# A change to a kernel

A Trainium2 kernel in raw Bass for eight cores. Each change is traced through the code before it is run; then its result is given, and at the end why.

## The inputs

From the reference program:

~~~python
kernel_name = 'mk_recurrent_d1_jaxref_1024_a2216e'
def setup_inputs(seed: int = 0):
    np.random.seed(seed)
    _w = jnp.asarray
    def _L0_attn_setup():
        import jax, jax.numpy as jnp
        import numpy as np
        import math
        from functools import partial
        N_HEAD = 16
        CHUNK = 64
        key = jax.random.key(seed)
        ks = jax.random.split(key, 5)
        B, T, D = (4, 4096, 1024)
        s = 0.02
        return {'x': jax.random.normal(ks[0], (B, T, D), jnp.float32), 'Wq': jax.random.normal(ks[1], (D, D), jnp.float32) * s, 'Wk': jax.random.normal(ks[2], (D, D), jnp.float32) * s, 'Wv': jax.random.normal(ks[3], (D, D), jnp.float32) * s, 'Wo': jax.random.normal(ks[4], (D, D), jnp.float32) * s, 'alpha_raw': jnp.zeros((1, N_HEAD, 1, 1), jnp.float32), 'beta_raw': jnp.zeros((1, N_HEAD, 1, 1), jnp.float32)}
    _L0_attn_in = _L0_attn_setup()
    def _L0_ffn_setup():
        import math
        import jax, jax.numpy as jnp
        import numpy as np
        B, T, D = (4, 4096, 1024)
        H = 16
        HD = D // H
        CAP = int(4096 * 0.125)
        DFF = int(D * 4 * 2 / 3)
        EPS = 1e-06
        def rmsnorm(x, g):
            return x * jax.lax.rsqrt(jnp.mean(x * x, axis=-1, keepdims=True) + EPS) * g
        key = jax.random.key(seed)
        ks = jax.random.split(key, 9)
        s = lambda k, shape: jax.random.normal(k, shape, jnp.float32) * 0.02
        return {'x': jax.random.normal(ks[0], (B, T, D), jnp.float32), 'w_router': s(ks[1], (D,)), 'W_qkv': s(ks[2], (3 * D, D)), 'W_out': s(ks[3], (D, D)), 'g1': jnp.ones((D,), jnp.float32), 'g2': jnp.ones((D,), jnp.float32), 'W1': s(ks[4], (DFF, D)), 'W2': s(ks[5], (DFF, D)), 'W3': s(ks[6], (D, DFF))}
    _L0_ffn_in = _L0_ffn_setup()
    _d = {
        "L0_attn_x": _L0_attn_in["x"],
        "L0_attn_Wq": _L0_attn_in["Wq"],
        "L0_attn_Wk": _L0_attn_in["Wk"],
        "L0_attn_Wv": _L0_attn_in["Wv"],
        "L0_attn_Wo": _L0_attn_in["Wo"],
        "L0_attn_alpha_raw": _L0_attn_in["alpha_raw"],
        "L0_attn_beta_raw": _L0_attn_in["beta_raw"],
        "L0_ffn_w_router": _L0_ffn_in["w_router"],
        "L0_ffn_W_qkv": _L0_ffn_in["W_qkv"],
        "L0_ffn_W_out": _L0_ffn_in["W_out"],
        "L0_ffn_g1": _L0_ffn_in["g1"],
        "L0_ffn_g2": _L0_ffn_in["g2"],
        "L0_ffn_W1": _L0_ffn_in["W1"],
        "L0_ffn_W2": _L0_ffn_in["W2"],
        "L0_ffn_W3": _L0_ffn_in["W3"],
    }
    _x0 = _d["L0_attn_x"]
    _d["L0_attn_x"] = jax.random.normal(jax.random.fold_in(jax.random.key(seed), 1), (16, 2048, 1024), dtype=_x0.dtype)
    del _x0
    return _d
~~~

## The kernel

This version passes the check below. Parts that the changes do not touch are left out, as marked.

~~~python
from contextlib import ExitStack
import numpy as np
import concourse.bass as bass
import concourse.mybir as mybir
from concourse.bass_utils import run_bass_kernel_spmd
from concourse.bass_core_rust import IndirectOffsetOnAxis
F32 = mybir.dt.float32
BF16 = mybir.dt.bfloat16
I32 = mybir.dt.int32
U8 = mybir.dt.uint8
AF = mybir.ActivationFunctionType
ALU = mybir.AluOpType
# ... lines 13 to 15 left out
class Arena:
# ... lines 17 to 20 left out
    def mark(self):
        return self.off
    def reset(self, mark=0):
        self.off = mark
    def al(self, shape, dtype):
        sz = DTSZ[dtype]
        free = 1
        for d in shape[1:]:
            free *= d
        nb = free * sz
        off = (self.off + 127) & ~127
        assert off + nb <= self.nbytes, f"arena overflow: need {nb} at {off}, cap {self.nbytes}"
        self.off = off + nb
        v = self.ap[:, off:off + nb].bitcast(dtype)
        if len(shape) == 3:
            v = v.rearrange("p (a b) -> p a b", a=shape[1])
        elif len(shape) == 4:
            v = v.rearrange("p (a b c) -> p a b c", a=shape[1], b=shape[2])
        if shape[0] < 128:
            v = v[0:shape[0]]
        return v
class Signals:
# ... lines 43 to 48 left out
    def up(self, name, inst, by=1):
        inst.then_inc(self.sem[name], by)
        self.n[name] += by
    def mark(self, label, name):
        self.at[label] = (self.sem[name], self.n[name])
    def of(self, *label):
        return self.at.get(label, (None, 0))
# ... lines 56 to 58 left out
    def _call(self, *args, **kw):
        return self
# ... lines 61 to 69 stand in the diff
}
def build_program(cfg):
    T = cfg["T"]
    R = cfg["R"]
    D = 1024
    H = 16
    DH = 64
    C = 64
    NCH = T // C
    NT = T // 128
    CAP = T // 4
    NCAP = CAP // 128
# ... lines 82 to 89 stand in the diff
    nc = bass.Bass("TRN2", target_bir_lowering=False, detect_race_conditions=True)
    def ext(name, shape, dt=F32):
        return nc.dram_tensor(name, shape, dt, kind="ExternalInput").ap()
    def internal(name, shape, dt=F32):
        return nc.dram_tensor(name, shape, dt, kind="Internal").ap()
    x_in = ext("x", [R, T, D])
# ... lines 96 to 99 left out
    wqkvT_d = ext("wqkvT", [D, 3 * D])
    woutT_d = ext("woutT", [D, D])
    g12_d = ext("g12", [128, 2, D])
    w12_d = ext("w12", [KFF, 128, 8, 256])
    w3T_d = ext("w3T", [DFFP, D])
# ... lines 105 to 112 left out
    y_out = nc.dram_tensor("y", [R, T, D], F32, kind="ExternalOutput").ap()
    xnb_dram = internal("xnb_dram", [R, T, D], BF16)
    idx_dram = [internal(f"idx_dram{i}", [CAP, 1], I32) for i in range(R)]
# ... lines 116 to 122 stand in the diff
    w3b_dram = internal("w3b_dram", [DFFP, D], BF16)
    ctx = ExitStack()
    def sbf(n, s, d=F32):
        return ctx.enter_context(nc.sbuf_tensor(n, s, d))
    with ctx:
# ... lines 128 to 144 left out
        rstd_sb = [sbf(f"rstd_sb{i}", [128, NT]) for i in range(R)]
        nmr_sb = [sbf(f"nmr_sb{i}", [128, NT]) for i in range(R)]
# ... lines 147 to 150 left out
        rki32 = [sbf(f"rki32_{i}", [128, NT], I32) for i in range(R)]
        idx_sb = [sbf(f"idx_sb{i}", [128, NCAP], I32) for i in range(R)]
# ... lines 153 to 161 left out
        ar = Arena(AR[:], ARENA_KB * 1024)
        wk_sb = ar.al([128, 8, D], BF16)
        wv_sb = ar.al([128, 8, D], BF16)
        wq_sb = ar.al([128, 8, D], BF16)
        wo_sb = ar.al([128, 8, D], BF16)
        base = ar.mark()
        xnT = [ar.al([128, 8, 512], BF16) for _ in range(3)]
        qT_sb = [ar.al([128, NP, 512], BF16) for _ in range(2)]
# ... lines 170 to 196 left out
        tie_t = [ar.al([128, 128], BF16) for _ in range(2)]
        ar.reset(beside)
        xe_t = [ar.al([128, D], F32) for _ in range(4)]
# ... lines 200 to 213 stand in the diff
        qkT_sb = ar.al([128, 16, CAP], BF16)
# ... lines 215 to 246 stand in the diff
                    e.wait_ge(s, value)
        def rows(j):
            return slice(j * 128, (j + 1) * 128)
# ... lines 250 to 257 left out
        def over(cols8):
            return cols8.unsqueeze(2).to_broadcast([128, NP, C])
# ... lines 260 to 270 stand in the diff
                return []
            return {25: [(0, 0)], 26: [(0, 1)], 27: [(0, 2)], 28: [(0, 3)], 31: [(1, 0), (1, 1)]}.get(n, [])
        def load(e, name, out, in_, *label):
            sig.up(name, e.dma_start(out=out, in_=in_), 16)
            sig.mark(label, name)
# ... lines 276 to 280 left out
        def load_window(e, r, w):
            for j in range(4 * w, 4 * w + 4):
                e.wait_ge(*of("xnb stored", r, j))
            if w >= 3:
                e.wait_ge(*of("vproj mm", r, WIN * (w - 2) - 1))
            for kt in range(8):
                sig.up(f"w{w}", e.dma_start(out=xnT[w % 3][:, kt, :], in_=xnb_dram[r, cols(w), rows(kt)],
                                            transpose=True), 16)
            sig.mark(("xnT", r, w), f"w{w}")
# ... lines 290 to 292 left out
        def store_selected(e, r, qb):
            e.wait_ge(*of("p h", r, qb))
            load(e, f"xs{qb}", xsel_dram[r, rows(qb), :], x_t[qb][:], "xsel stored", r, qb)
            load(e, f"hs{qb % 2}", hb_dram[r, rows(qb), :], xnb_t[qb % 2][:], "h stored", r, qb)
        def load_index(e, r):
            e.wait_ge(*of("index", r))
# ... lines 299 to 328 stand in the diff
            if r:
# ... lines 330 to 345 stand in the diff
            for o in range(3):
                ff_slab(e, r, o)
            e.wait_ge(*of("f v mm", r, NCAP - 1, 1))
            for a in range(2):
                load(e, "qk1", wA_sb[:, :, cols(a)], wqkv[:, :, a, 1, :], "f wqk", r, 1)
            e.wait_ge(*of("f qk mm", r, 3, 1))
            load(e, "wou", wB_sb[:], woutb_dram.rearrange("(k p) o -> p k o", p=128), "wout", r)
# ... lines 353 to 360 stand in the diff
            load(e, "w32", w3_sb[1][0][:], w3[:, 0:16, cols(1)], "w3", r, 1, 0)
            for o in range(SLABS, KFF):
                ff_slab(e, r, o)
        def sync_program(e):
# ... lines 365 to 380 left out
            e.wait_ge(*of("score", 0, NT - 1))
            for j in range(4):
                load_x(e, 1, j)
            for n in range(NCH):
# ... lines 385 to 393 left out
                if n == 13:
                    load_index(e, 0)
# ... lines 396 to 401 stand in the diff
            for qb in range(NCAP):
                store_selected(e, 1, qb)
# ... lines 404 to 436 stand in the diff
            sig.mark(label, "po")
        def scale_kv(e, r, n):
# ... lines 439 to 451 left out
        def scale_E(e, r, j):
            w = 128 * (j % 4 + 1)
            e.wait_ge(*of("f rec", r, j))
            po_done(e.tensor_tensor(E_sb[j % 4][:, :, 0:w], E_sb[j % 4][:, :, 0:w],
# ... lines 456 to 469 stand in the diff
            sig.up("sc", e.indirect_dma_start(
                out=idx_dram[r], out_offset=IndirectOffsetOnAxis(rki32[r][:, j:j + 1], 0),
                in_=tok_sb[r][:, j:j + 1], in_offset=None, bounds_check=last, oob_is_err=False), 16)
            sig.mark(("index", r), "sc")
        def gather_rows(e, r, last):
            e.wait_ge(*of("idx", r))
            for qb in range(NCAP):
                if r:
                    e.wait_ge(*of("xsel stored", 0, qb))
                else:
                    e.wait_ge(*of("score", 1, NT - NCAP + qb))
                    e.wait_ge(*of("xnb", 1, NT - NCAP + qb))
                sig.up(f"xg{r}", e.indirect_dma_start(
                    out=x_t[qb][:], out_offset=None, in_=x_in.rearrange("r t d -> (r t) d"),
# ... lines 484 to 496 stand in the diff
            last_x = e.alloc_register("last_x")
            e.reg_mov(last_x, R * T - 1)
            for name, w, d in (("wk", wk_sb, wqkvT3_d[1]), ("wv", wv_sb, wqkvT3_d[2]),
                               ("wq", wq_sb, wqkvT3_d[0]), ("wo", wo_sb, woT_d)):
                sig.up(name, e.dma_start(out=w[:], in_=d.rearrange("(k p) o -> p k o", p=128)), 16)
                sig.mark((name,), name)
# ... lines 503 to 513 stand in the diff
                if n == 22:
                    gather_rows(e, 0, last_x)
# ... lines 516 to 518 left out
                if n == 30:
                    gather_rows(e, 1, last_x)
            barrier(e, "gpsimd", "feed forward")
# ... lines 522 to 539 stand in the diff
            sig.mark(label, "ac")
# ... lines 541 to 544 left out
        def inverse_root(e, key, out, tmp, in_, *label):
            e.wait_ge(*of(key, *label))
            ac_done(e.activation(tmp, in_, AF.Ln), key, "ln", *label)
            e.wait_ge(*of(key, "ln", *label))
# ... lines 549 to 552 left out
        def ln_rows(e, r, j):
            c = slice(j, j + 1)
            e.wait_ge(*of("nmr", r, j))
            if j >= 2:
                e.wait_ge(*of("xnb stored", r, j - 2))
            elif r:
                e.wait_ge(*of("xnb stored", 0, NT - 2 + j))
            ac_done(e.activation(xnb_t[j % 2][:], x_t[j % 4][:], AF.Identity, bias=nmr_sb[r][:, c],
                                 scale=rstd_sb[r][:, c]), "xnb", r, j)
# ... lines 562 to 577 left out
        def copy_s(e, r, m, nn):
            if m >= 2:
                e.wait_ge(*of("s stored", r, m - 2))
            ac_copy(e, ("s", r, m, nn), st_sb[m % 2][:, cols(nn)], VB, ("wo mm", r, m, nn))
        def copy_NL(e, r, n, li):
            out = NUL_sb[n % 2][(li + 1) % 2]
            ac_copy(e, ("L", r, n, li), out[:, 2, :, :], blk(L_B), ("L mm", r, n, li))
            if li < 4:
                ac_copy(e, ("N", r, n, li), out[:, 0, :, :], NU_B[:, :, 0, :], ("U mm", r, n, li))
            sig.mark(("NL", r, n, li), "ac")
        def copy_co(e, r, n):
            ac_copy(e, ("co", r, n), coT_sb[(n // 2) % 2][:, :, half(n % 2)], blk(VB), ("out mm", r, n))
        def ac_chunk(e, r, n):
            ahead = n + 1 < NCH
            tiles = ahead_of(n) if r == 0 else ()
# ... lines 593 to 608 stand in the diff
                ac_copy(e, ("Mn", r, n), Mn_sb[:], blk(GB), ("Mn mm", r, n))
            if tiles:
# ... lines 611 to 624 stand in the diff
                inverse_root(e, "p mean", prs_sb[:, qb, 5:6], prs_sb[:, qb, 4:5], prs_sb[:, qb, 3:4], b, qb)
            if r == 0 and n in SPREAD:
                q = SPREAD.index(n)
                if q == 0:
                    e.wait_ge(*of("counts", 0, NT - 1))
# ... lines 630 to 634 left out
            ac_copy(e, ("attnT", r, n), attnT_sb[:], blk(AB), ("attnT mm", r, n))
        def ac_chunks_end(e, r):
            copy_s(e, r, NT - 2, 1)
# ... lines 638 to 650 stand in the diff
                ac_done(e.activation(qkT_sb[:, 8 * a + hp, :], pb[0], AF.Copy, scale=1.0 if a else 0.125),
# ... lines 652 to 654 left out
            for j in range(NF + 3):
                if j < NF:
# ... lines 657 to 660 left out
                    elif r:
                        e.wait_ge(*of("gp stored", r - 1))
                    for i in range(2):
                        ac_done(e.activation(E_sb[j % 4][:, i, 0:w], pbW[1 + j % 2][:, 512 * i:512 * i + w], AF.Exp,
                                             bias=fmax_sb[j % 4][:, i:i + 1], accum_out=fsum_sb[j % 4][:, i:i + 1]),
# ... lines 666 to 671 left out
            for qb in range(NCAP):
# ... lines 673 to 676 left out
                ac_copy(e, ("f2 hT", r, qb), hT_sb[:, :, rows(qb)], tr_bank(qb), ("f2 mm", r, qb))
            for o in range(KFF):
                e.wait_ge(*of("w1 mm", r, o))
# ... lines 680 to 685 stand in the diff
        def scalar_program(e):
# ... lines 687 to 700 left out
            barrier(e, "scalar", "feed forward")
            ac_feed_forward(e, 0)
            ac_feed_forward(e, 1)
            barrier(e, "scalar", "second")
# ... lines 705 to 714 stand in the diff
            sig.mark(label, "dv")
        def statistics(e, bn, mv, ve, x, key, *label):
            for h in range(2):
                dv_done(e.bn_stats(bn[:, h, :], x[:, cols(h)]), key, "bn", *label)
            e.wait_ge(*of(key, "bn", *label))
            dv_done(e.bn_aggr(mv, bn.rearrange("p a b -> p (a b)")), key, "mv", *label)
            e.wait_ge(*of(key, "mv", *label))
# ... lines 722 to 725 left out
        def ln_score(e, r, j):
            if j >= 2:
                e.wait_ge(*of("score", r, j - 2))
            elif r:
                e.wait_ge(*of("score", 0, NT - 1))
# ... lines 731 to 736 left out
        def score_quarter(e, r, q):
# ... lines 738 to 752 left out
            elif r:
                e.wait_ge(*of("spread", 0, T // 512 - 1))
# ... lines 755 to 757 left out
        def count_before(e, r, j):
            mine = sc_sb[r][:, j:j + 1]
            e.wait_ge(*of("sbcast", r, T // 512 - 1))
# ... lines 761 to 774 left out
        def ranks(e, r):
            e.wait_ge(*of("counts", r, NT - 1))
# ... lines 777 to 790 left out
        def select_rows(e, r, qb):
# ... lines 792 to 795 left out
            if qb >= 2:
                e.wait_ge(*of("h stored", r, qb - 2))
            elif r:
                e.wait_ge(*of("h stored", 0, qb + 2))
            else:
                e.wait_ge(*of("xnb stored", 1, NT - 2 + qb))
# ... lines 802 to 814 left out
        def mask_G(e, r, n):
            e.wait_ge(*of("G mm", r, n))
            dv_done(e.tensor_tensor(NUL_sb[n % 2][0][:, 0:3:2, :, :].rearrange("p a h c -> p a (h c)"),
                                    GB.unsqueeze(1).to_broadcast([128, 2, 512]),
# ... lines 819 to 825 stand in the diff
            if li == 1:
                e.wait_ge(*of("ka", r, n))
            if li < 4:
                e.wait_ge(*of("N", r, n, li))
            dv_done(e.tensor_tensor(after, NU_B[:, :, 1, :], before, ALU.add), "U", r, n, li)
# ... lines 831 to 857 left out
        def beside_late(e, n):
# ... lines 859 to 869 left out
            if n == 24:
# ... lines 871 to 901 stand in the diff
                norm_k(e, r, n + 1)
            e.wait_ge(*of("s max", r, n))
# ... lines 904 to 927 stand in the diff
            for qb in range(NCAP):
# ... lines 929 to 953 left out
            for qb in range(NCAP):
                for nn in range(2):
                    e.wait_ge(*of("wout mm", r, qb, nn))
# ... lines 957 to 964 left out
            for o in range(KFF):
                e.wait_ge(*of("w2 mm", r, o))
                e.wait_ge(*of("silu", r, o))
                dv_done(e.tensor_tensor(gT_sb[:, o, :], pb[2 * (o % 2) + 1], su_sb[o % 2][:], ALU.mult), "gT", r, o)
# ... lines 969 to 973 left out
        def vector_program(e):
# ... lines 975 to 995 left out
            barrier(e, "vector", "feed forward")
            dv_feed_forward(e, 0)
            dv_feed_forward(e, 1)
            barrier(e, "vector", "second")
# ... lines 1000 to 1009 stand in the diff
            sig.mark(label, "pe")
        def products(e, out, lhsT, rhs, first, starts=(0,)):
# ... lines 1012 to 1031 left out
        def kproj(e, r, n, part):
            if part == 0:
                e.wait_ge(*of("wk"))
                e.wait_ge(*of("xnT", r, n // WIN))
                if n >= 2 and (n - 2) // WIN + 1 < NCH // WIN:
                    e.wait_ge(*of("q", r, (n - 2) // WIN + 1, (n - 2) % WIN))
# ... lines 1038 to 1040 left out
        def vproj(e, r, n, part):
            if part == 0:
                e.wait_ge(*of("wv"))
# ... lines 1044 to 1047 left out
                pe_done(inst, "vproj mm", r, n)
        def qproj(e, r, w, hp):
# ... lines 1050 to 1059 stand in the diff
            if n >= 2:
                e.wait_ge(*of("Mn", r, n - 1))
# ... lines 1062 to 1065 left out
        def level(e, r, n, li):
            tile = NUL_sb[n % 2][li % 2]
            N, U, L = [tile[:, a, :, :] for a in range(3)]
            e.wait_ge(*of("NL", r, n, li - 1))
            if li < 5:
                pe_done(products(e, blk(L_B), N, L, True), "L mm", r, n, li)
            if li:
                e.wait_ge(*of("U", r, n, li - 1))
            elif n:
                e.wait_ge(*of("U", r, n - 1, LV - 1))
            if li < 4:
                inst = products(e, NU_B, L, tile[:, 0:2, :, :].rearrange("p a h c -> p h a c"), True, (0, 4))
            else:
                inst = products(e, NU_B[:, :, 1, :], L, U, True, (0, 4))
            pe_done(inst, "U mm", r, n, li)
# ... lines 1081 to 1092 left out
        def scores(e, r, n):
            if n:
                e.wait_ge(*of("attnT", r, n - 1))
            e.wait_ge(*of("q", r, n // WIN, NP - 1))
# ... lines 1097 to 1116 left out
        def project_out(e, r, m, nn):
            n = 2 * m + 2 + nn
            e.wait_ge(*of("wo"))
            e.wait_ge(*of("co", r, min(n, NCH) - 1))
# ... lines 1121 to 1132 left out
        def pe_chunks_begin(e, r):
# ... lines 1134 to 1138 left out
                qproj(e, r, 0, hp)
            k_transposed(e, r, 0)
# ... lines 1141 to 1175 stand in the diff
        def pe_chunks_end(e, r):
            outputs(e, r, NCH - 1)
# ... lines 1178 to 1183 left out
        def f_v(e, r):
            e.wait_ge(*of("f hT", r))
            e.wait_ge(*of("f wv", r))
            for qb in range(NCAP):
                for nn in range(2):
# ... lines 1189 to 1191 left out
                    elif r:
                        e.wait_ge(*of("xp", r - 1, 1, max(0, g - 2)))
# ... lines 1194 to 1208 left out
        def f_scores(e, r, j):
# ... lines 1210 to 1214 left out
            else:
                e.wait_ge(*of("f v", r, NCAP - 1, 1))
# ... lines 1217 to 1224 left out
        def f_turn(e, r, j):
# ... lines 1226 to 1228 left out
            elif r:
                e.wait_ge(*of("xp", r - 1, 1, NCAP - 1))
# ... lines 1231 to 1247 left out
        def f_turn_h(e, r, qb):
            e.wait_ge(*of("f2 h", r, qb))
            if qb >= 2:
                e.wait_ge(*of("f2 hT", r, qb - 2))
# ... lines 1252 to 1254 left out
        def pe_feed_forward(e, r):
# ... lines 1256 to 1266 left out
            e.wait_ge(*of("wout", r))
# ... lines 1268 to 1279 left out
            e.wait_ge(*of("f2 hT", r, NCAP - 1))
            for o in range(KFF):
                w = w12_sb[o % SLABS]
                e.wait_ge(*of("w12", r, o))
                if o >= 2:
                    e.wait_ge(*of("silu", r, o - 2))
# ... lines 1286 to 1288 left out
                if o >= 2:
                    e.wait_ge(*of("gT", r, o - 2))
# ... lines 1291 to 1293 left out
            e.wait_ge(*of("gT", r, KFF - 1))
            for nn in range(2):
                for part in range(2):
                    e.wait_ge(*of("w3", r, nn, part))
                for qb in range(NCAP):
                    if nn:
                        e.wait_ge(*of("xp", r, 0, qb))
# ... lines 1301 to 1304 left out
        def tensor_program(e):
# ... lines 1306 to 1308 left out
                spread(e, 0, q, pb[q])
            pe_chunks_begin(e, 0)
# ... lines 1311 to 1320 stand in the diff
            pe_chunks_end(e, 1)
            barrier(e, "tensor", "end")
# ... lines 1323 to 1334 left out
def make_consts(T, CAP):
    import ml_dtypes
    C = 64
# ... lines 1338 to 1351 left out
def make_inputs_map(cfg, xshard, Wq, Wk, Wv, Wo, alpha_raw, beta_raw, w_router,
                    W_qkv, W_out, g1, g2, W1, W2, W3):
    T, R, DFFP = cfg["T"], cfg["R"], cfg["DFFP"]
    CAP = T // 4
    D = 1024
# ... lines 1357 to 1376 left out
_CFG = dict(T=2048, R=2, DFFP=2816)
# ... lines 1378 to 1384 left out
def kernel(L0_attn_x, L0_attn_Wq, L0_attn_Wk, L0_attn_Wv, L0_attn_Wo,
# ... lines 1386 to 1389 left out
    base = make_inputs_map(_CFG, x[0:2], L0_attn_Wq, L0_attn_Wk, L0_attn_Wv,
# ... lines 1391 to 1400 left out
~~~

## The check

Each version is built for the chip and then run in the instruction-level simulator with its race detector on. The run must end, and the outputs must be finite and agree with the reference within bounds. A version can fail by a data race, a semaphore race, a deadlock, NaN or inf, wrong values, a read of memory that it has not written, or a refusal by the build. The simulator fills memory that was never written with NaN and refuses most reads of bytes that still belong to an earlier tile. The race detector takes semaphore waits and drains, with what follows from them, as order. Queue order serves between TensorE's matmuls and transposes, except in the row-tile case below; on another engine it does not order a compute instruction's write after an earlier compute instruction's read, whatever the distance. It also counts as data races, when nothing orders them, two engines on one PSUM bank and 32-partition quadrant, reads included; two matmuls from different row tiles of one tiling mode into one bank and quadrant; and two Pool instructions in which different Q7 cores both read or both write the same 16 partitions, the cores being counted from each operand's start partition. A wait on an engine's compute instruction covers its earlier compute instructions. Most reads of SBUF or PSUM bytes last written under another tensor's name are refused, padding included.

## Change 1, to the kernel above

~~~diff
--- before.py
+++ after.py
@@ -61,9 +61,9 @@
 SEMS = {
     "sync": ["cs", "x0", "x1", "x2", "x3", "xb0", "xb1", "ix0", "ix1", "w0", "w1", "w2", "w3", "st0", "st1",
              "xs0", "xs1", "xs2", "xs3", "hs0", "hs1", "hT", "fwv", "qk0", "qk1", "xsel", "wou", "wf0", "wf1", "wf2", "wf3", "wf4",
-             "w30", "w31", "w32", "w33", "gp", "ex0", "ex1", "ex2", "ex3", "es0", "es1", "es2", "es3",
+             "w30", "w31", "w32", "w33", "ex0", "ex1", "ex2", "ex3", "eg0", "eg1", "eg2", "eg3", "es0", "es1", "es2", "es3",
              "ey0", "ey1", "ey2", "ey3"],
-    "gpsimd": ["po", "sc", "xg0", "xg1", "wk", "wv", "wq", "wo", "pc", "ga0", "ga1", "ga2", "ga3"],
+    "gpsimd": ["po", "sc", "xg0", "xg1", "wk", "wv", "wq", "wo", "pc", "gx0", "gx1", "gs0", "gs1", "gp"],
     "scalar": ["ac"],
     "vector": ["dv"],
     "tensor": ["pe"],
@@ -82,8 +82,7 @@
     DFFP = cfg["DFFP"]
     KFF = DFFP // 128
     NF = 4 * (H // 2)
-    SLABS = 5
-    GROUPS = NCH // 4 + 1
+    SLABS = 3
     NP = H // 2
     LV = 6
     WIN = 8
@@ -116,7 +115,7 @@
     xsel_dram = internal("xsel_dram", [R, CAP, D])
     hb_dram = internal("hb_dram", [R, CAP, D], BF16)
     s_dram = internal("s_dram", [R, T, D], BF16)
-    gp_dram = [internal(f"gp_dram{i}", [CAP, D]) for i in range(R)]
+    g_dram = internal("g_dram", [R, T, D])
     wqkvb_dram = internal("wqkvb_dram", [D, 3 * D], BF16)
     woutb_dram = internal("woutb_dram", [D, D], BF16)
     w12b_dram = internal("w12b_dram", [KFF, 128, 8, 256], BF16)
@@ -200,14 +199,14 @@
         g_t = [ar.al([128, D], F32) for _ in range(4)]
         se_t = [ar.al([128, D], BF16) for _ in range(4)]
         ar.reset(base)
-        xsel_sb = ar.al([128, NCAP, D], F32)
-        mk_z = ar.mark()
-        z_sb = ar.al([128, NCAP, D], F32)
-        mk_h = ar.mark()
         h_sb = ar.al([128, NCAP, D], BF16)
         hT_sb = ar.al([128, 8, CAP], BF16)
         mk_wA = ar.mark()
         wA_sb = ar.al([128, 8, D], BF16)
+        mk_x = ar.mark()
+        xsel_sb = ar.al([128, NCAP, D], F32)
+        mk_z = ar.mark()
+        z_sb = ar.al([128, NCAP, D], F32)
         mk_wB = ar.mark()
         wB_sb = ar.al([128, 8, D], BF16)
         mk_qk = ar.mark()
@@ -215,32 +214,34 @@
         ET_sb = [ar.al([128, 2, NCAP, 128], BF16) for _ in range(3)]
         mk_oT = ar.mark()
         oT_sb = ar.al([128, 8, CAP], BF16)
-        w12_sb = [ar.al([128, 8, 256], BF16) for _ in range(3)]
+        w12_sb = [ar.al([128, 8, 256], BF16) for _ in range(SLABS)]
         ar.reset(mk_z)
         vn_sb = ar.al([128, NCAP, D], BF16)
         E_sb = [ar.al([128, 2, CAP], BF16) for _ in range(4)]
-        ar.reset(mk_h)
-        su_sb = [ar.al([128, CAP], F32) for _ in range(2)]
         ar.reset(mk_qk)
         gT_sb = ar.al([128, KFF, CAP], BF16)
         ar.reset(mk_wA)
         w3a_sb = [ar.al([128, 16, 512], BF16)]
         ar.reset(mk_oT)
         w3a_sb.append(ar.al([128, KFF - 16, 512], BF16))
+        su_sb = [ar.al([128, CAP], F32)]
+        ar.reset(mk_x)
+        w3b_sb = [ar.al([128, 16, 512], BF16)]
         ar.reset(mk_wB)
-        w3b_sb = [ar.al([128, KFF - 16, 512], BF16)]
-        w12_sb += [ar.al([128, 8, 256], BF16) for _ in range(2)]
-        ar.reset(base)
-        w3b_sb.insert(0, ar.al([128, 16, 512], BF16))
+        w3b_sb.append(ar.al([128, KFF - 16, 512], BF16))
+        gate_t = [ar.al([128, D], F32) for _ in range(2)]
+        su_sb.append(ar.al([128, CAP], F32))
         w3_sb = (w3a_sb, w3b_sb)
         pbW = [ctx.enter_context(nc.psum_tensor(f"pbW{i}", [128, 1024], F32)) for i in range(4)]
         pb = [pbW[i // 2][:, (i % 2) * 512:(i % 2) * 512 + 512] for i in range(8)]
         sem = {n: ctx.enter_context(nc.semaphore("s_" + n)) for ns in SEMS.values() for n in ns}
         sig = Signals(sem)
         of = sig.of
-        def barrier(e, who, *key):
+        def passed(who, *key):
             for n in SEMS[who]:
                 sig.mark((*key, n), n)
+        def barrier(e, who, *key):
+            passed(who, *key)
             for n in sem:
                 s, value = of(*key, n)
                 if value > 0:
@@ -260,11 +261,19 @@
         NU_B = pbW[0][:].rearrange("p (h a c) -> p h a c", h=NP, a=2)
         L_B, S_B = pb[2], pb[3]
         KB, VB, GB, AB = pb[4], pb[5], pb[6], pb[7]
+        def q_bank(w, hp):
+            return AB if w == 0 and hp % 2 else KB
         def ahead_of(n):
             return (2 * (n - 8), 2 * (n - 8) + 1) if 8 <= n < 16 else ()
-        def group(k):
-            first = [(0, 2 * k), (0, 2 * k + 1)] if k < NCH // 4 else []
-            return first + ([(1, 2 * k - 2), (1, 2 * k - 1)] if k else [])
+        last_at = [n for n in range(1, NCH) if n % 2 or n <= 4 or n >= 6]
+        last_at.remove(NCH - 3)
+        last_tiles, firsts = [], iter(range(NT))
+        for n in last_at:
+            last_tiles.append((1, (n - 6) // 2) if n >= 6 and n % 2 == 0 else
+                              (1, NT - 3) if n == NCH - 1 else (0, next(firsts)))
+        last_tiles += [(1, NT - 2), (1, NT - 1)]
+        last_at += [NCH, NCH]
+        load_at = [min(max(0, n - 2), NCH - 4) for n in last_at[:-3]] + [NCH - 2, NCH, NCH]
         SPREAD = (10, 12, 14, 16)
         def selected_at(r, n):
             if r:
@@ -299,30 +308,31 @@
             sig.up(f"ix{r}", e.dma_start(out=idx_sb[r][:], in_=idx_dram[r].rearrange("(n p) o -> p (n o)", p=128),
                                          allow_slow_non_contiguous=True), 16)
             sig.mark(("idx", r), f"ix{r}")
-        def load_last(e, k):
-            for t, (r, m) in enumerate(group(k)):
-                if k:
-                    store_y(e, k - 1, t) if t == 3 else None
-                    if t < len(group(k - 1)):
-                        e.wait_ge(*of("y", k - 1, t))
-                e.wait_ge(*of("s stored", r, m))
-                load(e, f"ex{t}", xe_t[t][:], x_in[r, rows(m), :], "ex", k, t)
-                load(e, f"es{t}", se_t[t][:], s_dram[r, rows(m), :], "es", k, t)
-        def store_y(e, k, t):
-            if t < len(group(k)):
-                r, m = group(k)[t]
-                e.wait_ge(*of("out", k, t))
-                load(e, f"ey{t}", y_out[r, rows(m), :], xe_t[t][:], "y", k, t)
+        def load_last(e, i):
+            r, m = last_tiles[i]
+            if i >= 4:
+                e.wait_ge(*of("y", i - 4))
+            e.wait_ge(*of("s stored", r, m))
+            load(e, f"ex{i % 4}", xe_t[i % 4][:], x_in[r, rows(m), :], "ex", i)
+            load(e, f"es{i % 4}", se_t[i % 4][:], s_dram[r, rows(m), :], "es", i)
+            load(e, f"eg{i % 4}", g_t[i % 4][:], g_dram[r, rows(m), :], "eg", i)
+        def store_y(e, i):
+            r, m = last_tiles[i]
+            e.wait_ge(*of("out", i))
+            load(e, f"ey{i % 4}", y_out[r, rows(m), :], xe_t[i % 4][:], "y", i)
         def ff_slab(e, r, o):
             if o >= SLABS:
                 e.wait_ge(*of("w2 mm", r, o - SLABS))
             load(e, f"wf{o % SLABS}", w12_sb[o % SLABS][:], w12b_dram[o], "w12", r, o)
-        def ff_begin(e, r):
+        def ff_first(e, r):
             wqkv = wqkvb_dram.rearrange("(k p) (a b c) -> p k a b c", p=128, a=3, b=2)
             e.wait_ge(*of("h stored", r, NCAP - 2))
             e.wait_ge(*of("h stored", r, NCAP - 1))
             if r:
                 e.wait_ge(*of("w2 mm", r - 1, KFF - 1))
+            else:
+                e.wait_ge(*of("out mm", 0, NCH - WIN - 1))
+                e.wait_ge(*of("casts"))
             for kt in range(8):
                 sig.up("hT", e.dma_start(out=hT_sb[:, kt, :], in_=hb_dram[r, :, rows(kt)], transpose=True), 16)
             sig.mark(("f hT", r), "hT")
@@ -330,16 +340,16 @@
                 e.wait_ge(*of("w3 mm", r - 1, 0, NCAP - 1))
             for b in range(2):
                 load(e, "fwv", wA_sb[:, :, cols(b)], wqkv[:, :, 2, b, :], "f wv", r)
+        def ff_begin(e, r):
+            wqkv = wqkvb_dram.rearrange("(k p) (a b c) -> p k a b c", p=128, a=3, b=2)
             if r:
-                for qb in range(NCAP):
-                    store_gp(e, r - 1, qb)
                 e.wait_ge(*of("w3 mm", r - 1, 1, NCAP - 1))
+                for i in range(2):
+                    e.wait_ge(*of("g stored", r - 1, NT - 2 + i))
+                e.wait_ge(*of("gT", r - 1, KFF - 1))
             for a in range(2):
                 load(e, "qk0", wB_sb[:, :, cols(a)], wqkv[:, :, a, 0, :], "f wqk", r, 0)
             load(e, "xsel", xsel_sb[:], xsel_dram[r].rearrange("(n p) d -> p n d", p=128), "f xsel", r)
-        def store_gp(e, r, qb):
-            e.wait_ge(*of("silu p", r, qb))
-            load(e, "gp", gp_dram[r][rows(qb), :], z_sb[:, qb, :], "gp stored", r)
         def ff_rest(e, r):
             wqkv = wqkvb_dram.rearrange("(k p) (a b c) -> p k a b c", p=128, a=3, b=2)
             w3 = w3b_dram.rearrange("(k p) o -> p k o", p=128)
@@ -353,8 +363,6 @@
             e.wait_ge(*of("f qk mm", r, NP - 1, 1))
             load(e, "w30", w3_sb[0][0][:], w3[:, 0:16, cols(0)], "w3", r, 0, 0)
             e.wait_ge(*of("wout mm", r, NCAP - 1, 1))
-            for o in (3, 4):
-                ff_slab(e, r, o)
             load(e, "w31", w3_sb[0][1][:], w3[:, 16:KFF, cols(0)], "w3", r, 0, 1)
             e.wait_ge(*of("z", r, NCAP - 1, 1))
             load(e, "w33", w3_sb[1][1][:], w3[:, 16:KFF, cols(1)], "w3", r, 1, 1)
@@ -396,6 +404,7 @@
                 if 25 <= n < 29:
                     store_selected(e, 0, n - 25)
                 if n == 29:
+                    ff_first(e, 0)
                     load_index(e, 1)
             for m in (NT - 2, NT - 1):
                 store_s(e, 0, m)
@@ -404,33 +413,29 @@
             barrier(e, "sync", "feed forward")
             ff_begin(e, 0)
             ff_rest(e, 0)
+            ff_first(e, 1)
             ff_begin(e, 1)
             ff_rest(e, 1)
-            for qb in range(NCAP):
-                store_gp(e, 1, qb)
+            e.wait_ge(*of("f2 mm", 1, NCAP - 1))
+            load_window(e, 1, 0)
+            e.wait_ge(*of("w2 mm", 1, KFF - 1))
+            load_window(e, 1, 1)
             barrier(e, "sync", "second")
-            load_window(e, 1, 0)
-            load_window(e, 1, 1)
             for n in range(NCH):
                 if n % WIN == 0 and n // WIN + 2 < NCH // WIN:
                     load_window(e, 1, n // WIN + 2)
                 if n >= 4 and n % 2 == 0:
                     store_s(e, 1, (n - 4) // 2)
-                k = n // 4
-                if n % 4 == 2:
-                    load_last(e, k)
-                if k and n % 4 == 0:
-                    store_y(e, k - 1, 0)
-                if k and n % 4 == 1:
-                    store_y(e, k - 1, 1)
-                    store_y(e, k - 1, 2)
+                for i in range(len(last_tiles)):
+                    if load_at[i] == n:
+                        load_last(e, i)
+                    if last_at[i] == n - 1:
+                        store_y(e, i)
             for m in (NT - 2, NT - 1):
                 store_s(e, 1, m)
-            for t in range(4):
-                store_y(e, GROUPS - 2, t)
-            load_last(e, GROUPS - 1)
-            for t in range(2):
-                store_y(e, GROUPS - 1, t)
+                load_last(e, 2 * NT - 2 + (m + 2 - NT))
+            for i in range(2 * NT - 3, 2 * NT):
+                store_y(e, i)
             barrier(e, "sync", "end")
         def po_done(inst, *label):
             sig.up("po", inst)
@@ -456,14 +461,14 @@
                                     frec_sb[j % 4][:].unsqueeze(2).to_broadcast([128, 2, w]), ALU.mult), "E", r, j)
         def cast_weights(e, piece):
             if piece < 8:
-                out, in_ = wqkvb_dram[rows(piece), :], wqkvT_d[rows(piece), :]
+                out, in_ = [w[rows(piece), :].rearrange("p (a o) -> a p o", a=3) for w in (wqkvb_dram, wqkvT_d)]
             elif piece == 8:
-                out, in_ = woutb_dram, woutT_d
+                out, in_ = [w.rearrange("(a p) o -> p a o", a=8) for w in (woutb_dram, woutT_d)]
             elif piece < 9 + KFF:
-                out, in_ = w12b_dram[piece - 9], w12_d[piece - 9]
+                out, in_ = [w[piece - 9].rearrange("p (a k) c -> a p (k c)", a=2) for w in (w12b_dram, w12_d)]
             else:
                 part = slice(256 * (piece - 9 - KFF), 256 * (piece - 8 - KFF))
-                out, in_ = w3b_dram[part, :], w3T_d[part, :]
+                out, in_ = [w[part, :].rearrange("(a p) o -> p a o", a=2) for w in (w3b_dram, w3T_d)]
             sig.up("pc", e.dma_start(out=out, in_=in_), 16)
         def scatter_tokens(e, r, j, last):
             e.wait_ge(*of("ranks", r))
@@ -484,13 +489,27 @@
                     in_offset=IndirectOffsetOnAxis(idx_sb[r][:, qb:qb + 1], 0),
                     bounds_check=last, oob_is_err=False), 16)
             sig.mark(("xr", r), f"xg{r}")
-        def gather_gate(e, k, t, last):
-            r, m = group(k)[t]
-            e.wait_ge(*of("g", k, t))
-            sig.up(f"ga{t}", e.indirect_dma_start(
-                out=g_t[t][:], out_offset=None, in_=gp_dram[r],
-                in_offset=IndirectOffsetOnAxis(rki32[r][:, m:m + 1], 0), bounds_check=last, oob_is_err=False), 16)
-            sig.mark(("ga", k, t), f"ga{t}")
+        def gate_rows(e, r):
+            e.wait_ge(*of("wout mm", r, NCAP - 1, 1))
+            for j in range(NT + 1):
+                if j < NT:
+                    if j >= 2:
+                        e.wait_ge(*of("g stored", r, j - 2))
+                    sig.up(f"gx{j % 2}", e.dma_start(out=gate_t[j % 2][:], in_=x_in[r, rows(j), :]), 16)
+                    sig.mark(("gx", r, j), f"gx{j % 2}")
+                if j:
+                    e.wait_ge(*of("g", r, j - 1))
+                    sig.up(f"gs{(j - 1) % 2}", e.dma_start(out=g_dram[r, rows(j - 1), :], in_=gate_t[(j - 1) % 2][:]), 16)
+                    sig.mark(("g stored", r, j - 1), f"gs{(j - 1) % 2}")
+        def scatter_gate(e, r, last):
+            for i in range(2):
+                e.wait_ge(*of("g stored", r, NT - 2 + i))
+            for qb in range(NCAP):
+                e.wait_ge(*of("silu p", r, qb))
+                sig.up("gp", e.indirect_dma_start(
+                    out=g_dram.rearrange("r t d -> (r t) d"), out_offset=IndirectOffsetOnAxis(idx_sb[r][:, qb:qb + 1], 0),
+                    in_=z_sb[:, qb, :], in_offset=None, bounds_check=last, oob_is_err=False), 16)
+            sig.mark(("gp stored", r), "gp")
         def gpsimd_program(e):
             last = e.alloc_register("last_selected")
             e.reg_mov(last, CAP - 1)
@@ -503,11 +522,13 @@
             pieces = 9 + KFF + DFFP // 256
             scale_kv(e, 0, 0)
             for n in range(NCH):
-                if n + 1 < NCH:
+                if n + 2 < NCH:
                     scale_kv(e, 0, n + 1)
                 scale_attn(e, 0, n)
-                for piece in range(pieces * n // NCH, pieces * (n + 1) // NCH):
+                for piece in range(min(pieces, 2 * n), min(pieces, 2 * n + 2)):
                     cast_weights(e, piece)
+                if n == 28:
+                    sig.mark(("casts",), "pc")
                 if 8 <= n < 12:
                     for j in range(4 * (n - 8), 4 * (n - 7)):
                         scatter_tokens(e, 0, j, last)
@@ -522,18 +543,14 @@
             for r in range(R):
                 for j in range(NF):
                     scale_E(e, r, j)
+                gate_rows(e, r)
+                scatter_gate(e, r, last_x)
             barrier(e, "gpsimd", "second")
             scale_kv(e, 1, 0)
             for n in range(NCH):
-                k = n // 4
-                if n + 1 < NCH:
+                if n + 2 < NCH:
                     scale_kv(e, 1, n + 1)
                 scale_attn(e, 1, n)
-                if n % 4 == 3:
-                    for t in range(len(group(k))):
-                        gather_gate(e, k, t, last)
-            for t in range(2):
-                gather_gate(e, GROUPS - 1, t, last)
             barrier(e, "gpsimd", "end")
         def ac_done(inst, *label):
             sig.up("ac", inst)
@@ -593,16 +610,19 @@
             before = ahead_of(n - 1) if r == 0 and n else ()
             if n >= 3:
                 copy_s(e, r, (n - 3) // 2, (n - 1) % 2)
-            copy_NL(e, r, n, 0)
+            if ahead:
+                copy_NL(e, r, n, 0)
             if n:
                 ac_copy(e, ("W", r, n - 1), W_sb[:], blk(GB), ("W mm", r, n - 1))
                 copy_co(e, r, n - 1)
             if before:
                 ln_rstd(e, 1, before[1])
-            copy_NL(e, r, n, 1)
+            if ahead:
+                copy_NL(e, r, n, 1)
             if ahead:
                 square_k(e, r, n + 1)
-            copy_NL(e, r, n, 2)
+            if ahead:
+                copy_NL(e, r, n, 2)
             if ahead:
                 invert_norm(e, r, n + 1)
             if n:
@@ -611,14 +631,16 @@
                 ln_rstd(e, 1, tiles[0])
             for b, qb in selected_at(r, n):
                 inverse_root(e, "p var", prs_sb[:, qb, 2:3], prs_sb[:, qb, 1:2], prs_sb[:, qb, 0:1], b, qb)
-            copy_NL(e, r, n, 3)
+            if ahead:
+                copy_NL(e, r, n, 3)
             if ahead:
                 copy_kT(e, r, n + 1)
             e.wait_ge(*of("s sub", r, n))
             ac_done(e.activation(sm_sb[:], sm_sb[:], AF.Exp, scale=0.125), "exp", r, n)
             if ahead:
                 copy_v(e, r, n + 1)
-            copy_NL(e, r, n, 4)
+            if ahead:
+                copy_NL(e, r, n, 4)
             if tiles:
                 ln_rows(e, 1, tiles[0])
             for b, qb in selected_at(r, n):
@@ -638,13 +660,10 @@
             copy_co(e, r, NCH - 1)
             for nn in range(2):
                 copy_s(e, r, NT - 1, nn)
-        def last_gate(e, k):
-            for t, (r, m) in enumerate(group(k)):
-                e.wait_ge(*of("ex", k, t))
-                if k and t < len(group(k - 1)):
-                    e.wait_ge(*of("out", k - 1, t))
-                ac_done(e.activation(g_t[t][:], xe_t[t][:], AF.Silu, bias=nmr_sb[r][:, m:m + 1],
-                                     scale=rstd_sb[r][:, m:m + 1]), "g", k, t)
+        def gate(e, r, j):
+            e.wait_ge(*of("gx", r, j))
+            ac_done(e.activation(gate_t[j % 2][:], gate_t[j % 2][:], AF.Silu, bias=nmr_sb[r][:, j:j + 1],
+                                 scale=rstd_sb[r][:, j:j + 1]), "g", r, j)
         def ac_feed_forward(e, r):
             def copy_qk(hp, a):
                 e.wait_ge(*of("f qk mm", r, hp, a))
@@ -680,6 +699,8 @@
                 if o >= 2:
                     e.wait_ge(*of("gT", r, o - 2))
                 ac_done(e.activation(su_sb[o % 2][:], pb[2 * (o % 2)], AF.Silu), "silu", r, o)
+                if 3 <= o < 3 + NT:
+                    gate(e, r, o - 3)
             for qb in range(NCAP):
                 e.wait_ge(*of("xp", r, 1, qb))
                 ac_done(e.activation(z_sb[:, qb, :], z_sb[:, qb, :], AF.Silu), "silu p", r, qb)
@@ -705,10 +726,7 @@
             ac_chunks_begin(e, 1)
             for n in range(NCH):
                 ac_chunk(e, 1, n)
-                if n % 4 == 3:
-                    last_gate(e, n // 4)
             ac_chunks_end(e, 1)
-            last_gate(e, GROUPS - 1)
             barrier(e, "scalar", "end")
         def dv_done(inst, *label):
             sig.up("dv", inst)
@@ -819,7 +837,7 @@
                                     mNL_sb[:].rearrange("p a h c -> p a (h c)"), ALU.mult), "NL", r, n, -1)
         def copy_q(e, r, w, hp):
             e.wait_ge(*of("q mm", r, w, hp))
-            dv_done(e.tensor_copy(qT_sb[w % 2][:, hp, :], KB), "q", r, w, hp)
+            dv_done(e.tensor_copy(qT_sb[w % 2][:, hp, :], q_bank(w, hp)), "q", r, w, hp)
         def add_U(e, r, n, li):
             before, after = [NUL_sb[n % 2][(li + k) % 2][:, 1, :, :] for k in range(2)]
             e.wait_ge(*of("U mm", r, n, li))
@@ -871,31 +889,32 @@
                 ranks(e, 1)
             for b, qb in selected_at(0, n):
                 select_rows(e, b, qb)
-        def gate_s(e, k, t):
-            e.wait_ge(*of("ga", k, t))
-            e.wait_ge(*of("es", k, t))
-            dv_done(e.tensor_tensor(g_t[t][:], se_t[t][:], g_t[t][:], ALU.mult), "sg", k, t)
-        def add_x(e, k, t):
-            e.wait_ge(*of("sg", k, t))
-            dv_done(e.tensor_tensor(xe_t[t][:], xe_t[t][:], g_t[t][:], ALU.add), "out", k, t)
-        def last_at(n, place):
-            k, t = n // 4 - 1, {(0, "late"): 0, (1, "early"): 1, (1, "late"): 2, (2, "early"): 3}.get((n % 4, place), 4)
-            return [(k, t)] if k >= 0 and t < len(group(k)) else []
+        def gate_s(e, i):
+            e.wait_ge(*of("eg", i))
+            e.wait_ge(*of("es", i))
+            dv_done(e.tensor_tensor(g_t[i % 4][:], se_t[i % 4][:], g_t[i % 4][:], ALU.mult), "sg", i)
+        def add_x(e, i):
+            e.wait_ge(*of("ex", i))
+            e.wait_ge(*of("sg", i))
+            dv_done(e.tensor_tensor(xe_t[i % 4][:], xe_t[i % 4][:], g_t[i % 4][:], ALU.add), "out", i)
         def dv_chunk(e, r, n):
             ahead = n + 1 < NCH
-            add_U(e, r, n, 0)
+            if ahead:
+                add_U(e, r, n, 0)
             if r == 0:
                 beside_early(e, n)
-            for k, t in last_at(n, "early") if r else ():
-                gate_s(e, k, t)
-                add_x(e, k, t)
-            add_U(e, r, n, 1)
+            last = [i for i in range(2 * NT) if r and last_at[i] == n]
+            for i in last if n < NCH - 1 else ():
+                gate_s(e, i)
+            if ahead:
+                add_U(e, r, n, 1)
             if n:
                 e.wait_ge(*of("state mm", r, n - 1))
                 dv_done(e.tensor_copy(Mt_sb[:], blk(S_B)), "Mt", r, n)
             if ahead:
                 sum_k(e, r, n + 1)
-            add_U(e, r, n, 2)
+            if ahead:
+                add_U(e, r, n, 2)
             e.wait_ge(*of("S mm", r, n))
             dv_done(e.tensor_reduce(smax_sb[:], blk(AB), axis=AX.X, op=ALU.max), "s max", r, n)
             if ahead:
@@ -904,24 +923,28 @@
             if n:
                 e.wait_ge(*of("attn", r, n - 1))
             dv_done(e.tensor_tensor(sm_sb[:], blk(AB), over(smax_sb[:]), ALU.subtract), "s sub", r, n)
-            add_U(e, r, n, 3)
+            if ahead:
+                add_U(e, r, n, 3)
             if r == 0:
                 beside_middle(e, n)
-            add_U(e, r, n, 4)
+            if ahead:
+                add_U(e, r, n, 4)
             e.wait_ge(*of("exp", r, n))
             dv_done(e.tensor_reduce(ssum_sb[:], sm_sb[:], axis=AX.X, op=ALU.add), "s sum", r, n)
             e.wait_ge(*of("s sum", r, n))
             dv_done(e.reciprocal(srec_sb[:], ssum_sb[:]), "s rec", r, n)
-            if ahead:
+            if n + 2 < NCH:
                 mask_G(e, r, n + 1)
-            add_U(e, r, n, 5)
+            if ahead:
+                add_U(e, r, n, 5)
             if n // WIN + 1 < NCH // WIN:
                 copy_q(e, r, n // WIN + 1, n % WIN)
             if r == 0:
                 beside_late(e, n)
-            for k, t in last_at(n, "late") if r else ():
-                gate_s(e, k, t)
-                add_x(e, k, t)
+            for i in last:
+                if n == NCH - 1:
+                    gate_s(e, i)
+                add_x(e, i)
         def dv_feed_forward(e, r):
             if r:
                 e.wait_ge(*of("gp stored", r - 1))
@@ -1000,10 +1023,9 @@
             dv_chunks_begin(e, 1)
             for n in range(NCH):
                 dv_chunk(e, 1, n)
-            for k in (GROUPS - 2, GROUPS - 1):
-                for t in range(len(group(k))):
-                    gate_s(e, k, t)
-                    add_x(e, k, t)
+            for i in (2 * NT - 2, 2 * NT - 1):
+                gate_s(e, i)
+                add_x(e, i)
             barrier(e, "vector", "end")
         def pe_done(inst, *label):
             sig.up("pe", inst)
@@ -1050,10 +1072,10 @@
             e.wait_ge(*of("wq"))
             e.wait_ge(*of("xnT", r, w))
             e.wait_ge(*of("kn", r, max(0, (w - 1) * WIN + hp + 1)))
-            if w == 0 and hp:
-                e.wait_ge(*of("q", r, w, hp - 1))
+            if w == 0 and hp >= 2:
+                e.wait_ge(*of("q", r, w, hp - 2))
             for kt in range(8):
-                inst = e.matmul(KB, wq_sb[:, kt, rows(hp)], xnT[w % 3][:, kt, :], start=kt == 0, stop=kt == 7)
+                inst = e.matmul(q_bank(w, hp), wq_sb[:, kt, rows(hp)], xnT[w % 3][:, kt, :], start=kt == 0, stop=kt == 7)
             pe_done(inst, "q mm", r, w, hp)
         def k_transposed(e, r, n):
             e.wait_ge(*of("kn", r, n))
@@ -1141,35 +1163,41 @@
             gram(e, r, 0)
         def pe_chunk(e, r, n):
             ahead = n + 1 < NCH
-            level(e, r, n, 0)
+            if ahead:
+                level(e, r, n, 0)
             if n:
                 forget(e, r, n - 1)
                 outputs(e, r, n - 1)
             if ahead:
                 kproj(e, r, n + 1, 0)
-            level(e, r, n, 1)
+            if ahead:
+                level(e, r, n, 1)
             if ahead:
                 kproj(e, r, n + 1, 1)
             if n:
                 state(e, r, n - 1)
-            level(e, r, n, 2)
+            if ahead:
+                level(e, r, n, 2)
             scores(e, r, n)
             if n:
                 state_transposed(e, r, n)
             if ahead:
                 vproj(e, r, n + 1, 0)
-            level(e, r, n, 3)
+            if ahead:
+                level(e, r, n, 3)
             if ahead:
                 k_transposed(e, r, n + 1)
                 vproj(e, r, n + 1, 1)
-            level(e, r, n, 4)
+            if ahead:
+                level(e, r, n, 4)
             if r == 0 and n in SPREAD:
                 spread(e, 1, SPREAD.index(n), AB)
-            if ahead:
+            if n + 2 < NCH:
                 gram(e, r, n + 1)
             if n // WIN + 1 < NCH // WIN:
                 qproj(e, r, n // WIN + 1, n % WIN)
-            level(e, r, n, 5)
+            if ahead:
+                level(e, r, n, 5)
             if n >= 2:
                 project_out(e, r, (n - 2) // 2, n % 2)
             attn_transposed(e, r, n)
@@ -1311,10 +1339,12 @@
             for n in range(NCH):
                 pe_chunk(e, 0, n)
             pe_chunks_end(e, 0)
-            barrier(e, "tensor", "feed forward")
+            passed("tensor", "feed forward")
+            e.wait_ge(*of("s", 0, NT - 1, 1))
             pe_feed_forward(e, 0)
             pe_feed_forward(e, 1)
-            barrier(e, "tensor", "second")
+            passed("tensor", "second")
+            e.wait_ge(*of("xp", 1, 1, NCAP - 1))
             pe_chunks_begin(e, 1)
             for n in range(NCH):
                 pe_chunk(e, 1, n)
~~~

### Trace

1. Hunks in order.
 - `SEMS`: drops the sync `gp` and `ga*`, adds `eg0-3`, `gx0-1`, `gs0-1` and a Pool `gp`. `SLABS` goes 5 to 3.
 - `gp_dram` becomes `g_dram [R,T,D]`.
 - Arena: `h_sb`, `hT_sb`, `wA_sb` move to `base`. `su_sb`, `w3b_sb`, `gate_t` get new places.
 - `passed` is split from `barrier`; `q_bank` lets w=0 odd hp use AB. `last_tiles`, `last_at`, `load_at` replace groups.
 - Sync: `load_last`, `store_y`, `ff_first` (r=0 at n=29), early `load_window(1,0/1)`.
 - Pool: reshaped casts, `gate_rows`, `scatter_gate`, shorter `scale_kv`.
 - ScalarE, VectorE, TensorE: the last chunk's levels are skipped, the gate moves into feed forward, and two TensorE barriers become single waits.

2. Arena offsets from `base`, in KiB: h 0-8, hT 8-16, wA 16-32, xsel 32-48, z 48-64, wB 64-80, qk 80-96, ET 96-102, oT 102-110, w12 110-122. The same pieces are reordered, so the top does not grow. gT is 22 KiB, 80-102, exactly qk plus ET. `w3a[1]` is 102-108 and `su[0]` 108-110, inside oT. At wB: `w3b[1]` 64-70, `gate_t` 70-78, `su[1]` 78-80. `w3b[0]` is 32-48, which is xsel.

3. Does `ff_first(e, 0)` at n=29 overwrite live attention data? hT covers `xnT[1]` (8-16), wA covers `xnT[2]` and `qT_sb[0]` (16-32). Window 1 is in `xnT[1]`, window 2 in `xnT[2]`, window 3 in `xnT[0]`. `qT_sb[0]` serves windows 0 and 2, last used by chunk 23. The wait is `of("out mm", 0, NCH - WIN - 1)`, that is 23, and it covers TensorE's earlier projections and scores. DRAM sources: `h stored` 2 and 3 cover the alternating sems `hs0`, `hs1`. The 42 cast pieces end at n=20, and `("casts",)` is marked at n=28 with the full `pc` count. Closed.

4. Do the r=1 reloads wait for r=0's readers? hT and slabs 0-2 follow `w2 mm 0,21`. wA follows `w3 mm 0,0,3`. wB and xsel follow `w3 mm 0,1,3`, `g stored` 14 and 15, and `gT 0,21`, which cover `w3b`, `gate_t` and `su`. oT for r=1 comes after `f wqk`, hence after `gT`. z is rewritten as vn and E only after `gp stored`, which VectorE and ScalarE both wait on. Slab 3 waits `w2 mm 0`. Closed.

5. Is `w32` into xsel early? It follows the wait `of("z", r, NCAP - 1, 1)`, after the last residual read that label names; `w33` into wB follows the same wait. `su[1]` and `gate_t` are written after `wout mm`, the last wB reader: Pool waits it by name, and `silu` through `w1 mm`, later on TensorE. Closed.

6. `gate_rows`: j=0 loads slot 0, `gx0`=16. j=1 loads slot 1, waits `g 0`, stores 0. j=2 waits `g stored 0`, then loads. j=16 stores 15. ScalarE serves j=0..15 at o=3..18, below KFF=22. No cycle: `gx j` needs only row j-2's gate. Each slot has its own semaphore, as the Trainium skill's DMA page asks for transfers in flight. Closed.

7. `scatter_gate`: index values address `(r t)`, as in `gather_rows`, and `last_x` is R*T-1. Could a gate-row store land after the scatter? It waits `g stored` 14 and 15, and `gate_rows` waited the earlier ones. `z_sb` is read after `silu p`. The four scatters carry distinct selected rows and the consumer waits the total. r=1's row stores follow `wout mm 1`, downstream of `gp stored 0` through VectorE. Closed.

8. `last_at` is 1..28, 30, 31, then 32, 32. Even n from 6 to 30 give (1,0)..(1,12), n=31 gives (1,13). The rest, 1-5 and odd 7..27, are 16 tiles of r=0. In all 32. `load_at`: 0, 0, 1, ..., 26, 28, 30, 32, 32. For n=16 the tile is (1,5), i=15, loaded at 14, where `store_s(1,5)` was just issued; y 11 (chunk 12) was stored at 13. i=28 loads at 28 after `store_s(1,12)`, i=29 at 30 after `store_s(1,13)`. i=30 and 31 wait y 26 and 27, stored at 28 and 29. Final stores are 29, 30, 31. ScalarE finishes s(1,12) in chunk 28 while VectorE needs it in chunk 30. No cycle, and no tile is missed.

9. Slot reuse for `xe_t`, `g_t`, `se_t`: the next load waits `y`, which waits `out`, which waits `sg`; that covers all three. `add_x` now waits `ex` itself. Closed.

10. TensorE without the barrier before feed forward: which engine could still read PSUM? The wait is `of("s", 0, NT - 1, 1)`, ScalarE's last instruction in `ac_chunks_end`. VectorE's last PSUM read among the printed lines is `s sub 31`, which `exp 31` waits. `add_U(30, 5)` is earlier on VectorE. TensorE writes only PSUM; its SBUF inputs carry `f hT` and `f wv`. The others wait the `pe` count that `passed` records. Closed on the printed lines.

11. Before the second stage: `xp 1,1,3` is VectorE's last PSUM read; ScalarE's `silu` reads come earlier through `gT`. Early `load_window(1,0)` writes 0-8, h, after `f2 mm 1,3`; window 1 writes 8-16, hT, after `w2 mm 1,21`. Both last readers are covered.

12. `q_bank`: hp=1 writes AB, hp=2 KB after `q 0`, hp=3 AB after `q 1`. The first `scores` write to AB waits `q ... NP - 1`, hp=7. KB's last copy, hp=6, precedes it on VectorE. `kproj(1)` follows `level(0,0)`, which waits VectorE's mask. Whether the copies precede that mask in the begin routine is left out; the order of KB's last copy has not become later.

13. Skipped last chunk. The final state is unused, so levels 31, gram 31 and `scale_kv` 31 are dead. The printed waits name at most 30 for these: `U n-1` for n at most 30, `ka` inside guarded `add_U`. Does `forget(30)` still find GB free without gram 31's waits? `k_transposed(31)` is followed by `level(30,5)`, waiting `NL 30,4`, which ScalarE does after `copy_kT(31)`. Closed for that copy.

14. Does `forget(30)` still wait for `U 30,5`? Formerly `level(31,0)` waited `of("U", r, n - 1, LV - 1)` just before it. The body of `forget` is left out, so whether it has that wait itself cannot be settled. This is the largest open doubt; a missing wait would be a data race.

15. Casts: [3,128,1024], [128,8,1024], [2,128,1024] and [128,2,1024] match on both sides, and the dtype cast is issued by Pool, where the Trainium skill's DMA page permits it. Closed.

16. Weighing: no printed line gives a certain fault. The riskiest new access is the n=29 load over `xnT[2]` and `qT_sb[0]`, closed by `of("out mm", 0, NCH - WIN - 1)`. The remaining risk is a wait lost with the skipped levels (step 14), possible but not shown. The forecast is a pass.

Verdict before the run: it passes the check (chance of passing: 70 in 100).

### Result

The version passed the check. It also gave the right result on a Trainium2 chip.

## Why change 1 passed

A near version deadlocked:

~~~text
DeadlockException: Deadlock detected!
simulate(): machine quiescent with 5 timeline(s) still parked — deadlock:
  Core 0: SP waits for an instruction of its own.
  Core 0: SP is stuck at I-793 (EventSemaphore, just before kernel.py:282): s_st1 (Sem114) is 224 and must be >= 240. SP I-798 (DMACopy, kernel.py:282) would add 16, but comes 5 instructions after this wait, on the same engine; 1 more instruction would add to it.
  Core 0: PL is stuck at I-10131 (EventSemaphore): s_st0 (Sem113) is 240 and must be >= 256. SP I-812 (DMACopy, kernel.py:282) would add 16, but comes 19 instructions after I-793, where SP is stuck.
[cut]
~~~

From that version to this one:

~~~diff
--- before.py
+++ after.py
@@ -274,4 +274,5 @@
         last_tiles += [(1, NT - 2), (1, NT - 1)]
         last_at += [NCH, NCH]
+        load_at = [min(max(0, n - 2), NCH - 4) for n in last_at[:-3]] + [NCH - 2, NCH, NCH]
         SPREAD = (10, 12, 14, 16)
         def selected_at(r, n):
@@ -426,8 +427,6 @@
                 if n >= 4 and n % 2 == 0:
                     store_s(e, 1, (n - 4) // 2)
-                if n == 0:
-                    load_last(e, 0)
                 for i in range(len(last_tiles)):
-                    if last_at[i] == n + 2:
+                    if load_at[i] == n:
                         load_last(e, i)
                     if last_at[i] == n - 1:
~~~

The change was most breakable at the tail of the last stage, where one in-order SP program both stores the s tiles and loads them back. `load_last` waits `of("s stored", r, m)`, so SP must already have issued that store.

In the near version a tile loaded where `last_at[i] == n + 2`. Tile i=29 is (1,13) with `last_at` 31, so it loaded at n=29. But `store_s(e, 1, (n - 4) // 2)` issues (1,13) only at n=30. The message agrees: `s_st1` is 224 (8 odd tiles of r=0 and 6 of r=1, 14 × 16) and the wait wants 240, which I-798 would add five instructions later on SP itself. Pool's wait for 256 on `s_st0` is a consequence.

Tiles 30 and 31, with `last_at` 32, would have asked at n=30 for stores issued after the loop; the run stopped before that (not run).

Here `load_at` gives 30 for i=29, after that trip's store, and 32 for the last two, which no trip matches; they load after their own `store_s` in the closing loop. That SP cannot pass its own wait is stated by the message.

The trace in hindsight. The forecast was right. Step 8 decided it: recounted, 30 in-loop tiles plus two at 32, and each r=1 tile's load comes after its store, (1,5) at 14, (1,12) at 28, (1,13) at 30. 

Step 16 named the n=29 load over `xnT[2]` and `qT_sb[0]` as riskiest, while the near version broke in the tile schedule of step 8.

Step 14's doubt about `forget(30)` rested on left-out lines; the simulator run shows no race there. Step 12's remark that KB's last copy "has not become later" rests on a left-out routine, as do step 13's premise on `k_transposed`'s bank and step 10's "among the printed lines".

To carry over. When loads that read back a buffer are rescheduled in the same in-order engine program that issues its stores, check for every tile, the last ones above all, that the store is issued before the load's wait.
